# Scalar engine's MLP loop: order of the GELU groups and the copies of the normalised, transposed rows, and the waits around them

A Trainium2 kernel in raw Bass, reviewed for correctness before it was run.

## The reference

~~~python
import numpy as np
import jax
import jax.numpy as jnp
def _softmax(x, axis=-1):
    return jax.nn.softmax(x, axis=axis)
def _gelu(x):
    return jax.nn.gelu(x, approximate=True)
def _silu(x):
    return jax.nn.silu(x)
def _sigmoid(x):
    return jax.nn.sigmoid(x)
def _layernorm(x, axis=-1, eps=1e-5):
    m = jnp.mean(x, axis=axis, keepdims=True)
    v = jnp.var(x, axis=axis, keepdims=True)
    return (x - m) / jnp.sqrt(v + eps)
def _scatter_add(tgt, idx, src, axis=0):
    return tgt.at[idx].add(src)
def _segment_sum(src, seg, n):
    return jax.ops.segment_sum(src, seg, n)
kernel_name = 'mk_conv_seq_d1_conv_nhwc96_23ea7d'
def setup_inputs(seed: int = 0):
    np.random.seed(seed)
    _w = jnp.asarray
    def _rec_inputs():
        import jax
        import jax.numpy as jnp
        _gk = jax.random.key(seed)
        x = -0.0002221 + 1 * jax.random.normal(jax.random.fold_in(_gk, 1), (4, 256, 256, 96), jnp.float32)
        return x
    x = _rec_inputs()
    def _L0_conv_setup():
        import jax, jax.numpy as jnp
        import numpy as np
        EMBED = 96
        HEADS = 3
        KD = EMBED // HEADS
        WIN = 8
        SHIFT = 4
        EPS = 1e-06
        def _ln(x, g, b):
            m = jnp.mean(x, axis=-1, keepdims=True)
            v = jnp.mean(jnp.square(x - m), axis=-1, keepdims=True)
            return (x - m) * jax.lax.rsqrt(v + EPS) * g + b
        key = jax.random.key(seed)
        ks = jax.random.split(key, 8)
        d = EMBED
        s = 0.02
        def rn(k, shape):
            return jax.random.normal(k, shape, jnp.float32) * s
        return {'x': jax.random.normal(ks[0], (4, 256, 256, d), jnp.float32), 'ln1_g': jnp.ones((d,), jnp.float32), 'ln1_b': jnp.zeros((d,), jnp.float32), 'wq': rn(ks[1], (d, HEADS, KD)), 'bq': jnp.zeros((HEADS, KD), jnp.float32), 'wk': rn(ks[2], (d, HEADS, KD)), 'bk': jnp.zeros((HEADS, KD), jnp.float32), 'wv': rn(ks[3], (d, HEADS, KD)), 'bv': jnp.zeros((HEADS, KD), jnp.float32), 'wo': rn(ks[4], (HEADS, KD, d)), 'bo': jnp.zeros((d,), jnp.float32), 'ln2_g': jnp.ones((d,), jnp.float32), 'ln2_b': jnp.zeros((d,), jnp.float32), 'w1': rn(ks[5], (d, 4 * d)), 'b1': jnp.zeros((4 * d,), jnp.float32), 'w2': rn(ks[6], (4 * d, d)), 'b2': jnp.zeros((d,), jnp.float32)}
    _L0_conv_all = _L0_conv_setup()
    _L0_conv_in = {k: v for k, v in _L0_conv_all.items() if k in ('ln1_g', 'ln1_b', 'wq', 'bq', 'wk', 'bk', 'wv', 'bv', 'wo', 'bo', 'ln2_g', 'ln2_b', 'w1', 'b1', 'w2', 'b2', )}
    del _L0_conv_all
    return {
        "x": x,
        "L0_conv_ln1_g": _L0_conv_in["ln1_g"],
        "L0_conv_ln1_b": _L0_conv_in["ln1_b"],
        "L0_conv_wq": _L0_conv_in["wq"],
        "L0_conv_bq": _L0_conv_in["bq"],
        "L0_conv_wk": _L0_conv_in["wk"],
        "L0_conv_bk": _L0_conv_in["bk"],
        "L0_conv_wv": _L0_conv_in["wv"],
        "L0_conv_bv": _L0_conv_in["bv"],
        "L0_conv_wo": _L0_conv_in["wo"],
        "L0_conv_bo": _L0_conv_in["bo"],
        "L0_conv_ln2_g": _L0_conv_in["ln2_g"],
        "L0_conv_ln2_b": _L0_conv_in["ln2_b"],
        "L0_conv_w1": _L0_conv_in["w1"],
        "L0_conv_b1": _L0_conv_in["b1"],
        "L0_conv_w2": _L0_conv_in["w2"],
        "L0_conv_b2": _L0_conv_in["b2"],
    }
def reference(x, L0_conv_ln1_g, L0_conv_ln1_b, L0_conv_wq, L0_conv_bq, L0_conv_wk, L0_conv_bk, L0_conv_wv, L0_conv_bv, L0_conv_wo, L0_conv_bo, L0_conv_ln2_g, L0_conv_ln2_b, L0_conv_w1, L0_conv_b1, L0_conv_w2, L0_conv_b2):
    import jax
    import jax.numpy as jnp
    def _L0_conv_ref(x, ln1_g, ln1_b, wq, bq, wk, bk, wv, bv, wo, bo, ln2_g, ln2_b, w1, b1, w2, b2):
        import jax, jax.numpy as jnp
        import numpy as np
        EMBED = 96
        HEADS = 3
        KD = EMBED // HEADS
        WIN = 8
        SHIFT = 4
        EPS = 1e-06
        def _ln(x, g, b):
            m = jnp.mean(x, axis=-1, keepdims=True)
            v = jnp.mean(jnp.square(x - m), axis=-1, keepdims=True)
            return (x - m) * jax.lax.rsqrt(v + EPS) * g + b
        B, H, W, C = x.shape
        xs = jnp.roll(x, shift=(-SHIFT, -SHIFT), axis=(1, 2))
        win = xs.reshape(B, H // WIN, WIN, W // WIN, WIN, C)
        win = win.transpose(0, 1, 3, 2, 4, 5).reshape(-1, WIN * WIN, C)
        h = _ln(win, ln1_g, ln1_b)
        q = jnp.einsum('ntc,chd->nthd', h, wq) + bq
        k = jnp.einsum('ntc,chd->nthd', h, wk) + bk
        v = jnp.einsum('ntc,chd->nthd', h, wv) + bv
        scores = jnp.einsum('nqhd,nkhd->nhqk', q, k) * (1.0 / np.sqrt(KD))
        attn = jax.nn.softmax(scores, axis=-1)
        o = jnp.einsum('nhqk,nkhd->nqhd', attn, v)
        attn_out = jnp.einsum('nqhd,hdc->nqc', o, wo) + bo
        win = win + attn_out
        h2 = _ln(win, ln2_g, ln2_b)
        mlp = jax.nn.gelu(h2 @ w1 + b1, approximate=False) @ w2 + b2
        win = win + mlp
        x2 = win.reshape(B, H // WIN, W // WIN, WIN, WIN, C)
        x2 = x2.transpose(0, 1, 3, 2, 4, 5).reshape(B, H, W, C)
        return jnp.roll(x2, shift=(SHIFT, SHIFT), axis=(1, 2))
    def _gn(v, G=32, eps=1e-5):
        B_, H_, W_, C_ = v.shape
        g = v.reshape(B_, H_, W_, G, C_ // G)
        m = jnp.mean(g, axis=(1, 2, 4), keepdims=True)
        s = jnp.var(g, axis=(1, 2, 4), keepdims=True)
        return ((g - m) / jnp.sqrt(s + eps)).reshape(v.shape)
    def _ln_c(v, eps=1e-6):
        m = jnp.mean(v, axis=-1, keepdims=True)
        s = jnp.var(v, axis=-1, keepdims=True)
        return (v - m) / jnp.sqrt(s + eps)
    def _ln_t(v, eps=1e-5):
        m = jnp.mean(v, axis=-1, keepdims=True)
        s = jnp.var(v, axis=-1, keepdims=True)
        return (v - m) / jnp.sqrt(s + eps)
    def _to_tokens(v):
        B_, H_, W_, C_ = v.shape
        return v.reshape(B_, H_ * W_, C_)
    def _from_tokens(t, like):
        return t.reshape(like.shape)
    x = _L0_conv_ref(x, L0_conv_ln1_g, L0_conv_ln1_b, L0_conv_wq, L0_conv_bq, L0_conv_wk, L0_conv_bk, L0_conv_wv, L0_conv_bv, L0_conv_wo, L0_conv_bo, L0_conv_ln2_g, L0_conv_ln2_b, L0_conv_w1, L0_conv_b1, L0_conv_w2, L0_conv_b2)
    return x
_drawn_inputs = setup_inputs
def setup_inputs(seed=0):
    import zlib
    import numpy as np
    out = dict(_drawn_inputs(seed))
    spreads = {'L0_conv_ln1_g': (1.0, 0.6),
     'L0_conv_ln1_b': (0.0, 0.8),
     'L0_conv_bq': (0.0, 0.8),
     'L0_conv_bk': (0.0, 0.8),
     'L0_conv_bv': (0.0, 0.372),
     'L0_conv_bo': (0.0, 0.1),
     'L0_conv_ln2_g': (1.0, 0.6),
     'L0_conv_ln2_b': (0.0, 0.8),
     'L0_conv_b1': (0.0, 0.423),
     'L0_conv_b2': (0.0, 0.1)}
    factors = {'L0_conv_wq': 8.0, 'L0_conv_wk': 8.0, 'L0_conv_wv': 8.0}
    for name, (base, spread) in spreads.items():
        noise = np.random.default_rng([zlib.crc32(name.encode()), seed]).standard_normal(out[name].shape)
        drawn = base * np.exp(spread * noise) if base else spread * noise
        out[name] = jnp.asarray(drawn.astype(out[name].dtype))
    for name, factor in factors.items():
        out[name] = (out[name] * factor).astype(out[name].dtype)
    return out
~~~

## The kernel before

This version passed the check below.

Parts that the change does not touch are left out, as marked.

~~~python
from contextlib import ExitStack
import concourse.bass as bass
from concourse import mybir
FP32 = mybir.dt.float32
FP32R = mybir.dt.float32r
ALU = mybir.AluOpType
ACT = mybir.ActivationFunctionType
AXIS = mybir.AxisListType
IMAGES, HEIGHT, WIDTH, C = 4, 256, 256, 96
HEADS, KD, WIN, SHIFT = 3, 32, 8, 4
F = 4 * C
FCHUNKS = F // 128
EPS = 1e-6
SCALE = KD ** -0.5
P = 128
WROWS = IMAGES * HEIGHT // WIN
UNITS = 2 * WROWS
WINDOWS = WIDTH // WIN // 2
WT = WIN * WIN
TOK = WINDOWS * WT
TILES = TOK // P
QUADS = WINDOWS // 4
BATCH = 16
BATCH_ROWS = BATCH // 2
BATCHES = UNITS // BATCH
SLOTS = 2 * BATCH
ROW = WIDTH * C
SEG = WIN * C
ONES = C
LOAD_DMAS = (2, 6)
SHARES = TOK // 2
GROUP = 4 * C
AHEAD = 3
GELU_AHEAD = FCHUNKS + 1
LN_GROUP = 4
LN_OPS = 9
LN_CALLS = 12
BLOCK = 32
CBLOCKS = C // BLOCK
TBLOCKS = P // BLOCK
RUN = TILES * BLOCK
RING = 4
SPLIT_STEPS = ((0, 0), (1, 0), (0, 1))
def swin_block(nc, x, ln1_g, ln1_b, wq, bq, wk, bk, wv, bv, wo, bo, ln2_g, ln2_b, w1, b1, w2, b2, out):
    x_rows = x.rearrange("b (g r) w c -> (b g) r (w c)", r=SHIFT)
    out_rows = out.rearrange("b (g r) w c -> (b g) r (w c)", r=SHIFT)
    with ExitStack() as ctx:
        def sb(name, *shape, dtype=FP32):
            return ctx.enter_context(nc.sbuf_tensor(name, list(shape), dtype))
        def sb_split(name, *shape):
            return [sb(f"{name}_{half}", *shape, dtype=FP32R) for half in ("upper", "lower")]
        def sem(name):
            return ctx.enter_context(nc.semaphore(name))
# ... lines 54 to 63 left out
        oT = sb("oT", P, TOK)
        h2T = [sb_split(f"h2T_{which}", P, TOK) for which in ("even", "odd")]
        gelu = [sb(f"gelu_{which}", P, FCHUNKS, TOK) for which in ("even", "odd")]
        def flat_tile(t):
            return t.rearrange("p t c -> p (t c)")
        turned_dram = nc.dram_tensor("turned_rows", (RING, CBLOCKS, BLOCK, TBLOCKS, RUN), FP32, kind="Internal").ap()
# ... lines 70 to 101 left out
        psum = ctx.enter_context(nc.psum_tensor("psum", [P, 8, 512], FP32))
        S_BANKS = (1, 5, 4)
        PT_BANKS = (2, 7, 3)
        T_BANKS = (1, 2)
        QK_BANKS = (0, 2, 7, 0)
        PV_BANKS = (3, 6)
        V_BANKS = (6, 5)
        O_BANKS = (3, 6)
        UP_BANKS = ((4, 5, 1), (2, 7, 3))
        DOWN_BANKS = (0, 6)
# ... lines 112 to 152 left out
        h2_turned = sem("h2_turned")
        h2_left = sem("h2_left")
        h2_back = [sem("h2_back_even"), sem("h2_back_odd")]
        h2T_upper_early = sem("h2T_upper_early")
# ... lines 157 to 162 left out
        N_WEIGHT_DMAS = 15
# ... lines 164 to 190 left out
        def _(sp):
# ... lines 192 to 215 left out
            def send_turned(u, source, place):
                wait_apart(sp, h2_turned, u + 1)
                for cb in range(CBLOCKS):
                    sp.dma_start(turned_dram[place, cb].rearrange("c t x -> t c x"),
                                 source[:, RUN * cb:RUN * (cb + 1)]).then_inc(h2_left, 16)
            def fetch_turned(u, raw, place):
                wait_apart(sp, h2_left, 16 * CBLOCKS * (u + 1))
                sp.dma_start(raw, turned_dram[place].rearrange("b c t x -> (b c) (t x)"))\
                    .then_inc(h2_back[place % 2], 16)
# ... lines 225 to 264 left out
        def _(pool):
# ... lines 266 to 322 left out
            def normalise2(b, u, index):
# ... lines 324 to 328 left out
                nc.gpsimd.tensor_tensor(normed2[:, :, :],
                                        stream[:, u & (SLOTS - 1), :].rearrange("p (t c) -> p t c", c=C),
                                        per_tile(mean2), ALU.subtract).then_inc(centre_step, 1)
                pool.wait_ge(centre_step, AHEAD * b + index + 1)
                nc.gpsimd.tensor_tensor(normed2[:, :, :], normed2[:, :, :], per_tile(rstd2), ALU.mult)\
                    .then_inc(ln2_ready, 1)
# ... lines 335 to 354 left out
            pool.wait_ge(consts_set, 4)
            finish1(0, 0, 0, AHEAD)
            unite_hT(0)
            finish1(1, AHEAD, AHEAD, LN_GROUP)
            unite_hT(1)
            normalise_probs(0, 0)
# ... lines 361 to 363 left out
            with batches(mybir.EngineType.Pool) as b:
# ... lines 365 to 392 left out
                for j in range(BATCH):
# ... lines 394 to 400 left out
                    if j in (6, 9, 12):
                        at = j // 3 - 2
                        first = AHEAD + LN_GROUP * at
                        finish1(call + 8 + at, batch + BATCH + first, first, LN_GROUP)
                    if j == 14:
                        finish1(call + 11, batch + 2 * BATCH - 1, BATCH - 1, 1)
        @block.tensor
        def _(pe):
# ... lines 409 to 492 left out
            def attend(u, buffer):
                wait_apart(pe, pt_copied, HEADS * (u + 1))
                wait_apart(pe, attn_added, 2 * u + 2)
                for quad in range(QUADS):
                    for w in range(2):
                        at = (2 * quad + w) * WT
                        for parity in range(2):
                            keys = slice(WT * parity, WT * (parity + 1))
                            for h in range(HEADS):
                                last = nc.tensor.matmul(
                                    psum[KD * h:KD * (h + 1), PV_BANKS[parity], at:at + WT],
                                    v[keys, buffer, quad, w, KD * h:KD * (h + 1)],
                                    probsT[keys, h, quad, WT * w:WT * (w + 1)], start=True, stop=True)
                last.then_inc(pv_done, 1)
            def project_out(u, g):
                if g == 0:
                    pe.wait_ge(oT_copied, 2 * (u + 1))
                else:
                    pe.wait_ge(v_copied, 2 * (u + 2) + 1)
                for t in range(TILES // 2):
                    c = g * (TILES // 2) + t
                    for side in range(2):
                        last = nc.tensor.matmul(
                            psum[WT * side:WT * (side + 1), O_BANKS[g], t * C:(t + 1) * C],
                            oT[:, c * P + WT * side:c * P + WT * (side + 1)], wo_w[:, :],
                            start=True, stop=True)
                last.then_inc(o_done, 1)
            def attention_step(u, half, batch):
                back, middle, front = u, u + 1, u + 2
                if not absent(middle):
                    scores(middle)
                if not absent(back):
                    for h in range(HEADS):
                        transpose_probs(back, h, half)
                if batch is not None:
                    wait_apart(pe, mlp_added, 2 * batch + 2)
                if not absent(front):
                    project_qk(front, 0)
                    project_qk(front, 1)
                if not absent(back):
                    attend(back, half)
                if not absent(front):
                    project_qk(front, 2)
                    project_qk(front, 3)
                for g in range(2):
                    transpose1(u + 3, g)
                if not absent(front):
                    project_v(front)
                if not absent(back):
                    project_out(back, 0)
                    project_out(back, 1)
            def up(u, parity, part):
                pe.wait_ge(h2T_ready[part], u + 1)
                wait_apart(pe, gelu_done, 2 * FCHUNKS * u - FCHUNKS * (1 - part) + GELU_AHEAD)
                for j in range(FCHUNKS):
                    for step, (w, h) in enumerate(SPLIT_STEPS):
                        last = nc.tensor.matmul(psum[:, UP_BANKS[part][j], :],
                                                w1_split[w][:, j * P:(j + 1) * P],
                                                h2T[parity][h][:, part * SHARES:(part + 1) * SHARES],
                                                start=(step == 0), stop=(step == 2))
                    last.then_inc(up_done, 1)
            def down(u, parity):
                pe.wait_ge(gelu_done, 2 * FCHUNKS * (u + 1) + GELU_AHEAD)
                for part in range(2):
                    pe.wait_ge(mlp_added, 2 * u + part + 1)
                    for t in range(TILES // 2):
                        c = part * (TILES // 2) + t
                        for j in range(FCHUNKS):
                            for side in range(2):
                                last = nc.tensor.matmul(
                                    psum[WT * side:WT * (side + 1), DOWN_BANKS[part], t * C:(t + 1) * C],
                                    gelu[parity][:, j, c * P + WT * side:c * P + WT * (side + 1)], w2_w[:, j, :],
                                    start=(j == 0), stop=(j == FCHUNKS - 1))
                    last.then_inc(down_done, 1)
            for u in range(-AHEAD, 0):
                attention_step(u, 0, None)
            with batches(mybir.EngineType.PE) as b:
                batch = b * BATCH
                with pe.Fori(0, BATCH_ROWS) as r:
                    for half in (0, 1):
                        attention_step(batch + 2 * r + half, half, batch)
                wait_apart(pe, shift_done, HEADS * (batch + BATCH + 1))
                wait_apart(pe, v_copied, 2 * (batch + BATCH + 2))
                wait_apart(pe, hT_copied, 2 * (batch + BATCH + AHEAD) - 1)
                up(batch, 0, 0)
                wait_apart(pe, hT_copied, 2 * (batch + BATCH + AHEAD))
                wait_apart(pe, qk_copied, 4 * (batch + BATCH + 2))
                wait_apart(pe, attn_added, 2 * (batch + BATCH) + 2)
                with pe.Fori(0, BATCH // 2) as k:
                    u = batch + 2 * k
                    up(u, 0, 1)
                    up(u + 1, 1, 0)
                    down(u, 0)
                    up(u + 1, 1, 1)
                    with pe.If(k < BATCH // 2 - 1):
                        up(u + 2, 0, 0)
                    down(u + 1, 1)
                pe.wait_ge(gelu_done, 2 * FCHUNKS * (batch + BATCH) + GELU_AHEAD)
        @block.scalar
        def _(act):
            def absent(u):
                return isinstance(u, int) and u < 0
            def normalise1(u, index, g):
                if g == 0:
                    wait_apart(act, rstd1_ready, u + 1)
                    if not (isinstance(u, int) and u == 0):
                        wait_apart(act, t1_done, 2 * u)
                slot = u % SLOTS if isinstance(u, int) else u & (SLOTS - 1)
                for t in range(g * (TILES // 2), (g + 1) * (TILES // 2)):
                    last = nc.scalar.activation(normed1[:, t, :], stream[:, slot, t * C:(t + 1) * C], ACT.Identity,
                                                bias=shift1[:, index, t:t + 1], scale=rstd1[:, index, t:t + 1])
                last.then_inc(ln1_ready, 1)
            def copy_hT_upper(u, g):
                ordered = hT_split[0][0:C, :].rearrange("c (w k r) -> c k w r", w=WINDOWS, r=4)
                act.wait_ge(t1_done, 2 * u + g + 1)
                if g == 0 and not (isinstance(u, int) and u == 0):
                    act.wait_ge(hT_united, u)
                nc.scalar.activation(
                    ordered[:, 8 * g:8 * (g + 1), :, :],
                    psum[0:C, T_BANKS[g], :].rearrange("c (k w r) -> c k w r", k=8, r=4), ACT.Copy)\
                    .then_inc(hT_upper_copied, 1)
            def copy_qk(u, n):
                act.wait_ge(qk_done, 4 * u + n + 1)
                group, which = divmod(n, 2)
                nc.scalar.activation((qT, kT)[which][:, group * SHARES:(group + 1) * SHARES],
                                     psum[0:C, QK_BANKS[n], :], ACT.Copy).then_inc(qk_copied, 1)
            def copy_probsT(u, h):
                act.wait_ge(pt_done, HEADS * u + h + 1)
                nc.scalar.activation(probsT[:, h, :, :].rearrange("p q k -> p (q k)"),
                                     psum[:, PT_BANKS[h], :], ACT.Copy).then_inc(pt_copied, 1)
            def copy_v(u, buffer, g):
                act.wait_ge(v_done, 2 * u + g + 1)
                nc.scalar.activation(v[:, buffer, 2 * g:2 * g + 2, :, :].rearrange("p q w c -> p (q w c)"),
                                     psum[:, V_BANKS[g], 0:GROUP], ACT.Copy).then_inc(v_copied, 1)
            def exps(u, buffer, h):
                act.wait_ge(shift_done, HEADS * u + h + 1)
                block_p = probs[:, buffer, h, :, :]
                nc.scalar.activation(block_p, block_p, ACT.Exp, scale=SCALE).then_inc(exp_done, 1)
            def copy_oT(u, parity):
                act.wait_ge(pv_done, u + 1)
                ordered = oT[0:C, :].rearrange("c (k n a r) -> c a n k r", k=16, a=2, r=4)
                nc.scalar.activation(
                    ordered[:, parity, :, :, :],
                    psum[0:C, PV_BANKS[parity], :].rearrange("c (n k r) -> c n k r", k=16, r=4),
                    ACT.Copy).then_inc(oT_copied, 1)
            def attention_step(u, half, index):
                back, middle, front = u, u + 1, u + 2
                for g in range(2):
                    normalise1(u + 3, index, g)
                if not absent(back):
                    for h in range(HEADS):
                        copy_probsT(back, h)
                if not absent(front):
                    copy_qk(front, 0)
                    copy_qk(front, 1)
                if not absent(middle):
                    exps(middle, 1 - half, 0)
                if not absent(back):
                    copy_oT(back, 0)
                    copy_oT(back, 1)
                if not absent(middle):
                    exps(middle, 1 - half, 1)
                    exps(middle, 1 - half, 2)
                if not absent(front):
                    copy_qk(front, 2)
                for g in range(2):
                    copy_hT_upper(u + 3, g)
                if not absent(front):
                    copy_v(front, half, 0)
                    copy_v(front, half, 1)
                    copy_qk(front, 3)
            def gelus(u, parity, part):
                for j in range(FCHUNKS):
                    act.wait_ge(up_done, 2 * FCHUNKS * u + FCHUNKS * part + j + 1)
                    in_rows = gelu[parity][:, j, :].rearrange("p (t b i) -> p b t i", b=TBLOCKS, i=BLOCK)
                    nc.scalar.activation(
                        in_rows[:, 2 * part:2 * part + 2, :, :],
                        psum[:, UP_BANKS[part][j], :].rearrange("p (b t i) -> p b t i", b=2, i=BLOCK),
                        ACT.Gelu).then_inc(gelu_done, 1)
            def copy_h2T_upper(u, parity):
                act.wait_ge(h2_back[parity], 8 * (u - parity) + 16)
                for g in range(2):
                    tokens = slice(g * SHARES, (g + 1) * SHARES)
                    nc.scalar.activation(h2T[parity][0][0:C, tokens], raw_late[parity][:, tokens], ACT.Copy)\
                        .then_inc(h2T_upper_done, 1)
            act.sem_inc(gelu_done, GELU_AHEAD)
            act.wait_ge(rows_cleared, 5)
            act.dma_start(wo_w[ONES:ONES + 1, :], bo.rearrange("(a n) -> a n", a=1)).then_inc(weights_in, 16)
            act.wait_ge(consts_set, 4)
            nc.scalar.preload_act_table_set("natural_log_exp_and_others")
            for u in range(-AHEAD, 0):
                attention_step(u, u % 2, u + AHEAD)
            with batches(mybir.EngineType.Activation) as b:
                batch = b * BATCH
                nc.scalar.preload_act_table_set("natural_log_exp_and_others")
                with act.Fori(0, BATCH_ROWS) as r:
                    for half in (0, 1):
                        attention_step(batch + 2 * r + half, half, (2 * r + half + AHEAD) & (BATCH - 1))
                nc.scalar.preload_act_table_set("gelu_and_others")
                gelus(batch, 0, 0)
                with act.Fori(0, BATCH // 2 - 1) as k:
                    for odd in (0, 1):
                        j = 2 * k + odd
                        gelus(batch + j, odd, 1)
                        copy_h2T_upper(batch + j + 2, odd)
                        gelus(batch + j + 1, 1 - odd, 0)
                gelus(batch + BATCH - 2, 0, 1)
                gelus(batch + BATCH - 1, 1, 0)
                gelus(batch + BATCH - 1, 1, 1)
        @block.vector
        def _(dve):
            nc.vector.memset(minus_half[:, :], -0.5).then_inc(consts_set, 1)
            for rows in (qkv_w[C:P, :, :], wo_w[C:P, :], w1_w[C:P, :], hT[C:P, :], oT[C:P, :]):
                nc.vector.memset(rows, 0.0).then_inc(rows_cleared, 1)
            dve.wait_ge(rows_cleared, 5)
            for t in (hT, oT):
                nc.vector.memset(t[ONES:ONES + 1, :], 1.0).then_inc(consts_set, 1)
            dve.wait_ge(weights_in, 16 * (N_WEIGHT_DMAS + 1))
            nc.vector.tensor_scalar(qkv_w[0:C, :, :].rearrange("c i n -> c (i n)"),
                                    qkv_raw[:, :, :].rearrange("c i n -> c (i n)"),
                                    ln_cols[:, 0:1], None, ALU.mult).then_inc(weights_ready, 1)
            nc.vector.tensor_scalar(w1_w[0:C, :], w1_raw[:, :], ln_cols[:, 2:3], None, ALU.mult)\
                .then_inc(weights_ready, 1)
            dve.wait_ge(bias_folded, 1)
            dve.wait_ge(consts_set, 4)
            for upper, lower in (hT_split, *h2T):
                nc.vector.tensor_copy(upper[C:P, :], oT[C:P, :])
                nc.vector.tensor_tensor(lower[C:P, :], oT[C:P, :], oT[C:P, :], ALU.subtract)
            nc.vector.tensor_tensor(qkv_w[ONES:ONES + 1, :, :].rearrange("c i n -> c (i n)"),
                                    psum[ONES:ONES + 1, 0, 0:3 * C], bias_rows[ONES:ONES + 1, 0:3 * C],
                                    ALU.add).then_inc(weights_ready, 1)
            nc.vector.tensor_tensor(w1_w[ONES:ONES + 1, :], psum[ONES:ONES + 1, 1, 0:F],
                                    bias_rows[ONES:ONES + 1, 3 * C:3 * C + F], ALU.add)\
                .then_inc(weights_ready, 1)
            dve.wait_ge(weights_ready, 4)
            split = ((w1_w[:, :], [half[:, :] for half in w1_split]),
                     (qkv_w[:, 0:2, :], [half[:, :, :] for half in qk_split]))
            for whole, (upper, lower) in split:
                nc.vector.tensor_copy(upper, whole).then_inc(split_step, 1)
            dve.wait_ge(split_step, 2)
            for whole, (upper, lower) in split:
                nc.vector.tensor_tensor(lower, whole, upper, ALU.subtract).then_inc(weights_ready, 1)
            def slot_of(u):
                return u % SLOTS if isinstance(u, int) else u & (SLOTS - 1)
            def absent(u):
                return isinstance(u, int) and u < 0
            def statistics(u, index, stats, done):
                slot = slot_of(u)
                for c in range(TILES):
                    last = nc.vector.bn_stats(stats[:, index, c, :], stream[:, slot, c * C:(c + 1) * C])
                last.then_inc(done, 1)
            def statistics1(u, index, row, half):
                wait_apart(dve, x_loaded[half], 16 * LOAD_DMAS[half] * (row + 1))
                statistics(u, index, stats1, stats1_done)
            def copy_hT_lower(u, g):
                upper, lower = [half[0:C, :].rearrange("c (w k r) -> c k w r", w=WINDOWS, r=4)
                                for half in hT_split]
                dve.wait_ge(hT_upper_copied, 2 * u + g + 1)
                rows = slice(8 * g, 8 * (g + 1))
                nc.vector.tensor_tensor(
                    lower[:, rows, :, :],
                    psum[0:C, T_BANKS[g], :].rearrange("c (k w r) -> c k w r", k=8, r=4),
                    upper[:, rows, :, :], ALU.subtract).then_inc(hT_copied, 1)
            def maxima(u, h):
                if h == 0:
                    dve.wait_ge(scores_done, u + 1)
                nc.vector.tensor_reduce(
                    row_max[:, h, :], psum[:, S_BANKS[h], :].rearrange("p (t k) -> p t k", k=WT),
                    AXIS.X, ALU.max).then_inc(max_step, 1)
            def shift(u, buffer, h):
                dve.wait_ge(max_step, HEADS * u + h + 1)
                nc.vector.tensor_tensor(
                    probs[:, buffer, h, :, :], psum[:, S_BANKS[h], :].rearrange("p (t k) -> p t k", k=WT),
                    row_max[:, h, :].unsqueeze(2).to_broadcast((P, TILES, WT)),
                    ALU.subtract).then_inc(shift_done, 1)
            def sums(u, buffer, h):
                dve.wait_ge(exp_done, HEADS * u + h + 1)
                nc.vector.tensor_reduce(prob_sum[:, h, :], probs[:, buffer, h, :, :],
                                        AXIS.X, ALU.add).then_inc(sum_step, 1)
            def invert_sums(u):
                dve.wait_ge(sum_step, HEADS * (u + 1))
                if not (isinstance(u, int) and u == 0):
                    dve.wait_ge(probs_ready, HEADS * u)
                nc.vector.reciprocal(
                    prob_inv[:, :, :].rearrange("p h t -> p (h t)"),
                    prob_sum[:, :, :].rearrange("p h t -> p (h t)")).then_inc(inv_ready, 1)
            def add_into_stream(u, banks, g, added):
                part = stream[:, slot_of(u), g * GROUP:(g + 1) * GROUP]
                nc.vector.tensor_tensor(part, part, psum[:, banks[g], 0:GROUP], ALU.add).then_inc(added, 1)
            def add_attention(u, g):
                dve.wait_ge(o_done, 2 * u + g + 1)
                add_into_stream(u, O_BANKS, g, attn_added)
            def statistics2(u, index):
                wait_apart(dve, attn_added, 2 * (u + 1) + 2)
                statistics(u, index, stats2, stats2_done)
            def normalise2(u, index):
                wait_apart(dve, h2_turned, u)
                dve.wait_ge(rstd2_ready, u + 1)
                nc.vector.tensor_tensor(normed2[:, :, :],
                                        stream[:, slot_of(u), :].rearrange("p (t c) -> p t c", c=C),
                                        mean2[:, index, :].unsqueeze(2).to_broadcast((P, TILES, C)),
                                        ALU.subtract).then_inc(centre2_step, 1)
            def scale2(b, u, index):
                dve.wait_ge(centre2_step, (BATCH - AHEAD) * b + index - AHEAD + 1)
                nc.vector.tensor_tensor(normed2[:, :, :], normed2[:, :, :],
                                        rstd2[:, index, :].unsqueeze(2).to_broadcast((P, TILES, C)),
                                        ALU.mult).then_inc(ln2_ready, 1)
            def turn_h2(u, turned, first):
                dve.wait_ge(ln2_ready, u + 1)
                if not first:
                    wait_apart(dve, h2_left, 16 * CBLOCKS * u)
                nc.vector.transpose(turned.rearrange("p (b t i) -> p t b i", b=CBLOCKS, i=BLOCK),
                                    normed2[:, :, :].rearrange("p t (b i) -> p t b i", i=BLOCK))\
                    .then_inc(h2_turned, 1)
            def copy_h2T_lower(b, j, parity):
                first = slice(0, SHARES)
                dve.wait_ge(h2T_upper_done, 2 * (BATCH - 2) * b + 2 * (j - 2) + 1)
                nc.vector.tensor_tensor(h2T[parity][1][0:C, first], raw_late[parity][:, first],
                                        h2T[parity][0][0:C, first], ALU.subtract).then_inc(h2T_ready[0], 1)
            def add_mlp(u):
                dve.wait_ge(b2_added, u + 1)
                for g in range(2):
                    dve.wait_ge(down_done, 2 * u + g + 1)
                    add_into_stream(u, DOWN_BANKS, g, mlp_added)
            def attention_step(u, half):
                back, middle = u, u + 1
                if not absent(middle):
                    for h in range(HEADS):
                        maxima(middle, h)
                        shift(middle, 1 - half, h)
                    for h in range(HEADS):
                        sums(middle, 1 - half, h)
                    invert_sums(middle)
                for g in range(2):
                    copy_hT_lower(u + 3, g)
                if not absent(back):
                    for g in range(2):
                        add_attention(back, g)
            dve.sem_inc(mlp_added, 2)
            dve.sem_inc(attn_added, 2)
            for u in range(AHEAD):
                statistics1(u, u, u // 2, u % 2)
            for u in range(-AHEAD, 0):
                attention_step(u, u % 2)
                if u == -AHEAD:
                    for n in range(AHEAD, AHEAD + LN_GROUP):
                        statistics1(n, n, n // 2, n % 2)
            for n in range(AHEAD + LN_GROUP, BATCH):
                statistics1(n, n, n // 2, n % 2)
            with batches(mybir.EngineType.DVE) as b:
                batch_row = b * BATCH_ROWS
                batch = b * BATCH
                def whole_step(s):
                    attention_step(batch + s, s % 2)
                    statistics2(batch + s, s)
                for s in range(2):
                    whole_step(s)
                for n in range(AHEAD):
                    whole_step(2 + n)
                    statistics1(batch + BATCH + n, n, batch_row + BATCH_ROWS + n // 2, n % 2)
                whole_step(5)
                turn_h2(batch, turned_early, True)
                whole_step(6)
                whole_step(7)
                whole_step(8)
                turn_h2(batch + 1, turned_early, False)
                whole_step(9)
                whole_step(10)
                whole_step(11)
                turn_h2(batch + 2, turned_early, False)
                with dve.Fori(6, 8) as r:
                    for half in (0, 1):
                        attention_step(batch + 2 * r + half, half)
                        statistics2(batch + 2 * r + half, 2 * r + half)
                def mlp_step(j, parity, row, half):
                    normalise2(batch + j + 3, j + 3)
                    scale2(b, batch + j + 3, j + 3)
                    turn_h2(batch + j + 3, turned_late, False)
                    statistics1(batch + BATCH + AHEAD + j, AHEAD + j, batch_row + BATCH_ROWS + row, half)
                    copy_h2T_lower(b, j + 2, parity)
                    add_mlp(batch + j)
                with dve.Fori(0, 6) as k:
                    for odd in (0, 1):
                        mlp_step(2 * k + odd, odd, k + 1 + odd, 1 - odd)
                mlp_step(12, 0, 7, 1)
                copy_h2T_lower(b, BATCH - 1, 1)
                add_mlp(batch + BATCH - 3)
                add_mlp(batch + BATCH - 2)
                add_mlp(batch + BATCH - 1)
_INS = ["x", "L0_conv_ln1_g", "L0_conv_ln1_b", "L0_conv_wq", "L0_conv_bq", "L0_conv_wk", "L0_conv_bk",
        "L0_conv_wv", "L0_conv_bv", "L0_conv_wo", "L0_conv_bo", "L0_conv_ln2_g", "L0_conv_ln2_b",
        "L0_conv_w1", "L0_conv_b1", "L0_conv_w2", "L0_conv_b2"]
def kernel(**inputs):
    import numpy as np
    import concourse.bacc as bacc
    from concourse.bass_utils import run_bass_kernel_spmd
    nc = bacc.Bacc("TRN2", target_bir_lowering=False, num_devices=1)
    arrays, args = {}, []
    for name in _INS:
        a = np.ascontiguousarray(inputs[name])
        arrays[f"in_{name}"] = a
        args.append(nc.dram_tensor(f"in_{name}", a.shape, mybir.dt.from_np(a.dtype), kind="ExternalInput").ap())
    out = nc.dram_tensor("out", (IMAGES, HEIGHT, WIDTH, C), FP32, kind="ExternalOutput").ap()
    swin_block(nc, *args, out)
    result = run_bass_kernel_spmd(nc, [arrays], core_ids=[0])
    return result.results[0]["out"]
~~~

## The change

In the MLP phase the Scalar engine alternates between GELU on the up-projection's PSUM banks and copying the upper half of a later unit's transposed rows into `h2T`. The change runs part 0 of the next unit's GELU before that copy. PSUM banks are then released and `gelu_done` advances without waiting for the DRAM round trip of unit `j + 2`. One wait on `h2_left` per batch, placed ahead of the loop, holds the GELU writes until the three early sends of turned rows have left SBUF.

~~~diff
--- before.py
+++ after.py
@@ -689,14 +689,15 @@
                     for half in (0, 1):
                         attention_step(batch + 2 * r + half, half, (2 * r + half + AHEAD) & (BATCH - 1))
                 nc.scalar.preload_act_table_set("gelu_and_others")
                 gelus(batch, 0, 0)
+                wait_apart(act, h2_left, 16 * CBLOCKS * (batch + AHEAD))
                 with act.Fori(0, BATCH // 2 - 1) as k:
                     for odd in (0, 1):
                         j = 2 * k + odd
                         gelus(batch + j, odd, 1)
+                        gelus(batch + j + 1, 1 - odd, 0)
                         copy_h2T_upper(batch + j + 2, odd)
-                        gelus(batch + j + 1, 1 - odd, 0)
                 gelus(batch + BATCH - 2, 0, 1)
                 gelus(batch + BATCH - 1, 1, 0)
                 gelus(batch + BATCH - 1, 1, 1)
         @block.vector
~~~

## The check

The check is the build for the chip, then a run in the instruction-level simulator with its race detector on. The run must end, and the outputs must be finite and agree with the reference within bounds. The ways it can end:

A. it passes
B. a data race: two accesses to the same memory (SBUF, PSUM or DRAM) that nothing orders, a PSUM bank conflict among them
C. a semaphore race: a wait that different increments can meet, or an increment or clear that is not ordered with a wait and can change what the wait sees
D. deadlock or hang: instructions wait on each other for ever, whether the build finds the cycle, the simulator stops, or the run times out
E. NaN or inf turns up in an output or on the way
F. wrong values: finite, but they differ from the reference by more than the check allows
G. a read of memory that was never written or still holds another tile's data, or an access out of bounds
H. the build refuses the kernel: no space, an operand or instruction that the hardware rules do not allow, or a check of the builder such as low-precision accumulation
I. the chip stops the program with an error

## The review, before the run

The change alters only the Scalar engine's program order and adds one wait. The questions are which orderings the old position of `copy_h2T_upper` supplied, and whether the new order closes a cycle.

**GELU order and counts.** The sequence is still (0,0), then (j,1), (j+1,0) for j = 0..13, then (14,1), (15,0), (15,1). That is 32 groups of 3 increments, so every `gelu_done` threshold on PE keeps its meaning. For example, `up(u, part 0)` needs 6u+1 with the initial 4, which is 6u−3 real GELUs. UP bank reuse is unchanged.

**`gelu[1-odd]` reuse.** `gelus(j+1, 0)` overwrites the buffer that `down(j-1)` read. It waits for `up_done` of `up(j+1, 0)`, which PE issues after `down(j-1)` for both parities of j. Safe.

**`h2T[odd][0]` overwrite.** `copy_h2T_upper(j+2)` follows `gelus(batch + j, odd, 1)`, so both `up(j)` parts have finished reading. The lower-half subtractions of unit j precede those matmuls through `h2T_ready`. Running later cannot break this.

**Consumers of the copy.** `copy_h2T_lower` waits for `h2T_upper_done` at 28b + 2(j−2) + 1, and the copies keep their order. PE waits for `h2T_ready`. No shown code takes `gelu_done` as proof that the copy is done.

**Deadlock.** The new edge is `gelus(j+1,0)` before `copy_h2T_upper(j+2)`.
- `up(j+1,0)` needs `h2T_ready[0]` ≥ batch+j+2. That comes from `copy_h2T_lower(j+1)` in `mlp_step(j-1)`, whose upper copy ran one ACT iteration earlier (for j = 0 the unit is prepared early).
- For odd j, PE must also pass `down(j-1)`. It needs `add_mlp(j-2)` and all GELUs of j−1, and both depend only on earlier ACT iterations.
- `add_mlp(j)`, which follows lower(j+2) on DVE, gates `down(j+1)`. PE issues that after `up(j+1,0)`. No cycle appears.
- At the tail, j = 13 runs GELU(14,0), then copy(15). `up(15,0)` is first needed afterwards.

**Least trusted place: the first trip and shared memory.** Before, `gelus(batch+1, 1, 0)` ran after the `h2_back` wait for unit batch+2. That fetch waits for `h2_left` ≥ 48(batch+3), so all early sends had left. The definition of `turned_early` is not shown; an MLP-only buffer such as `gelu_odd` is a plausible home. If it lies there, moving the GELU loses that ordering.

The new `wait_apart(act, h2_left, 16 * CBLOCKS * (batch + AHEAD))` restores exactly it: batch+3 units, three DMAs each, 16 per DMA. It precedes every GELU write to `gelu_odd` in the batch. `gelus(batch, 0, 0)` comes before the wait, but it writes `gelu_even` and stood before the old wait too.

Early raw rows may share that buffer. Their DMA writes and reads reach ACT through `h2T_ready` and PE, and the attention phase's later Pool-to-PE handoffs probably order the rest. The Pool source is not visible, so some doubt remains.

**Is the new wait reachable and unambiguous?** `turn_h2(batch+2)` runs on DVE after `whole_step(11)`, during attention. Its send depends on nothing later in ACT's MLP work that the shown code reveals. DVE's own `turn_h2(batch+3)` already waits for the same value.

Sends for batch+3 start only after that DVE wait, so the three concurrent DMAs reach 48(batch+3) as a complete total and no later increment can stand in. The counter grows across batches like the other thresholds, and the largest wait here is 48·243 = 11664.

**PSUM and numerics.** The moved copy touches only SBUF. GELU banks 4, 5, 1, 2, 7, 3 stay disjoint from DOWN banks 0 and 6. The arithmetic, operands and table set are identical; `Copy` and `Gelu` already alternated under this set. No new shapes, buffers or uninitialised reads appear.

Chances: A 86%, B 6%, C 2%, D 3%, E 0.5%, F 1%, G 0.5%, H 0.5%, I 0.5%.

Forecast: A.

## The result

The version passed the check. It also gave the right result on a Trainium2 chip.

## An earlier try

An earlier version of this change failed with a data race:

~~~text
RaceCondition: Single-core race (core 0)
WRITE(gelu_odd) without proper synchronization with prior op READ(gelu_odd) that updates h2_left to 112, but this WRITE only waited on h2_left >= 96. The prior op is SDMA packets on HWDGE queue of SP (qSPDynamicHW) engines 0,1,2,3 (#151 on engine 0).
Prior Instruction I-229 :  SP DMACopy out=[dt.float32@turned_rows_set+196608:[[256, 4], [1024, 32], [1, 256]]] in=[dt.float32@gelu_odd_set+2048:[[3072, 128], [1, 1], [1, 256]]] queue=qSPDynamicHW mode=Copy oob_is_err=True cce_op=AluOpType.bypass single_packet=False ant_dge_precooked=False  update:S[h2_left]+=16
Current Instruction I-4396 : ACT Activation wait:S[up_done]>=R[Activation_tmp_4393] out=[dt.float32@gelu_odd_set+2048:[[3072, 128], [32, 2], [128, 8], [1, 32]]] in=[dt.float32@psum_set+512:[[4096, 128], [1, 512]], 0, 1, 0] func=ActivationFunctionType.Gelu  update:S[gelu_done]++1
~~~

From that version to this one:

~~~diff
--- before.py
+++ after.py
@@ -684,18 +684,19 @@
                 attention_step(u, u % 2, u + AHEAD)
             with batches(mybir.EngineType.Activation) as b:
                 batch = b * BATCH
                 nc.scalar.preload_act_table_set("natural_log_exp_and_others")
                 with act.Fori(0, BATCH_ROWS) as r:
                     for half in (0, 1):
                         attention_step(batch + 2 * r + half, half, (2 * r + half + AHEAD) & (BATCH - 1))
                 nc.scalar.preload_act_table_set("gelu_and_others")
                 gelus(batch, 0, 0)
+                wait_apart(act, h2_left, 16 * CBLOCKS * (batch + AHEAD))
                 with act.Fori(0, BATCH // 2 - 1) as k:
                     for odd in (0, 1):
                         j = 2 * k + odd
                         gelus(batch + j, odd, 1)
                         gelus(batch + j + 1, 1 - odd, 0)
                         copy_h2T_upper(batch + j + 2, odd)
                 gelus(batch + BATCH - 2, 0, 1)
                 gelus(batch + BATCH - 1, 1, 0)
                 gelus(batch + BATCH - 1, 1, 1)
~~~

## Which parts matter

Each of these was run through the same check:

- the change without its part at lines 693 to 693 (from `with act.Fori(0, BATCH // 2 - 1) as k:`) of the kernel before: failed with a data race ("RaceCondition: Single-core race (core 0) / WRITE(gelu_odd) without proper synchronization with prior op READ(gelu_odd) that updates h2_left to 112, but this WRITE only waited on h2_left >= 96. The prior op is SDMA packets on HWDGE queue of SP (qSPDynamicHW) engines 0,1,2,3 (#151 on engine 0). / Prior Instruction I-229 :  SP DMACopy out=[dt.float32@turned_rows_set+196608:[[256, 4], [1024, 32], [1, 256]]] in=[dt.float32@gelu_odd_set+2048:[[3072, 128], [1, 1], [1, 256]]] queue=qSPDynamicHW mode=Copy oob_is_err=True cce_op=AluOpType.bypass single_packet=Fals")
- the change without its part at lines 697 to 698 (from `copy_h2T_upper(batch + j + 2, odd)`) of the kernel before: passed the check

## Why

**What moved.** In the kernel before, the first GELU write to `gelu_odd` in a batch, `gelus(batch + 1, 1, 0)`, came after `copy_h2T_upper(batch + 2, 0)`. That copy waits on `h2_back[0]` for a count that is reached only when the fetch of unit batch+2 has come back. The fetch itself waits for `16 * CBLOCKS * (u + 1)` on `h2_left`, which is 48(batch+3). So the old order covered all three early sends by accident of position. The swap takes that away.

**Why it mattered.** The tool message shows that early turned rows lie inside `gelu_odd`. The send reads `gelu_odd_set+2048`, which is chunk 2 of a row of 3072. It writes `turned_rows_set+196608`, which is 2 × 98304 elements, so ring place 2. The count reaches 112 = 96 + 16, so this is the first of the three DMAs of unit 2. The Activation writes half of those 256 columns, among others, from `psum_set+512`, which is bank 1, the third of `UP_BANKS[0]`. It was covered only up to 96, which is units 0 and 1.

**What orders it now.** `wait_apart(act, h2_left, 16 * CBLOCKS * (batch + AHEAD))` asks for 48 × 3 = 144 in batch 0, ahead of the loop and so ahead of every GELU write to `gelu_odd` in the batch. `gelus(batch, 0, 0)` stands before the wait but writes `gelu_even`, as it did before.

**Why the count means completion.** The sends share one semaphore. The Trainium skill's "DMA: Bandwidth & Descriptors" says that an intermediate value does not tell which bytes have landed, and that later DMAs can fill in for earlier ones. Neither happens here. The threshold is the full total of batch+3 units, and the next send needs `turn_h2(batch + 3, turned_late, False)`, which waits for the same 48(batch+3) on DVE. A threshold one unit lower, 48(batch+2), is 96 in batch 0, the coverage the detector rejected; that exact variant was not run.

**Deadlock.** On ACT, `gelus(batch + j + 1, 1 - odd, 0)` now stands before `copy_h2T_upper(batch + j + 2, odd)`. The GELU waits for `up(j+1, 0)`. PE needs `h2T_ready[0]` for unit j+1, whose upper copy ran one ACT step earlier for j ≥ 1; for j = 0 that unit is not among the loop's copies. PE issues `up(j+1, 0)` after `down(j-1)` for both parities. That `down` needs the GELUs of j−1 and, through `mlp_added`, `add_mlp(j-2)`. Nothing shown in this chain waits for the copy of unit j+2. The new wait is met by the SP sends of DVE turns issued among the attention steps, before the MLP steps.

**Reuse in the next batch.** `turn_h2(batch, turned_early, True)` does not wait on `h2_left`. In a batch after the first, DVE reaches it only after the previous batch's `add_mlp(batch + BATCH - 1)`, which waits for the `down_done` of the last `down` that reads `gelu_odd`.

**What the runs decide.** With the swap and without the wait, the check fails with the race on `gelu_odd`; the earlier try is the same code and gives the same message. With the wait and the old order, the check passes. So the swap creates the need and the wait meets it.

**Not settled.** The message does not say which chain gave the 96; the fetch of unit 1 and DVE's wait in `turn_h2(batch + 2, ...)` both carry that number. No timing is shown, so nothing here says that the swap saves time. Placing the wait later in the loop was not run.

## On a chip

This version also gave the right result on a Trainium2 chip, so for this kernel the question of values is answered by the stated result. Whether the reordering makes the kernel faster on the chip is left open, since no timing is shown.

## The review in hindsight

The forecast was right. The deciding step was "Before, `gelus(batch+1, 1, 0)` ran after the `h2_back` wait for unit batch+2", followed by the count that the new wait "restores exactly it". The review also named `gelu_odd` as a plausible home for the early rows, without their definition in view. The race message confirms that home, and the run without the wait confirms that the wait is needed.

It closed the semaphore question properly too, by noting that DVE's `turn_h2(batch+3)` holds back any later increment.

There is one small omission. The deadlock part says "For odd j, PE must also pass `down(j-1)`". In the PE loop `up(u + 1, 1, 0)` also follows the previous trip's `down(u + 1, 1)`, so this holds for even j from 2 on as well, as the review's own paragraph on buffer reuse says. The conclusion is the same, because that `down` depends only on earlier ACT trips. The doubt over the early raw rows, "probably order the rest", was left open honestly; the race detector reported nothing there in the passing run.

## What to carry to other kernels

When an instruction is moved ahead of another that waits, list every access that the old wait ordered indirectly, above all for a buffer that is lent to another phase. If the order is lost, supply it again for each reader left unordered, before the first new write; where the readers are DMAs, check that the wait asks for the full total of all of them. When several DMAs share a semaphore, also find the line that keeps later DMAs from adding to it before the wait is met.
